# A change to a kernel

A Trainium2 kernel in raw Bass. Each change is traced through the code before it is run; then its result is given, and at the end why.

## The inputs

The reference program's inputs, by name, type and shape:

~~~text
x: float32 [32, 64, 512]
ctx_768: float32 [32, 512, 384]
mask_BxS2_bf1: bool [32, 512]
L0_xattn_Wq: float32 [512, 512]
L0_xattn_Wk: float32 [384, 512]
L0_xattn_Wv: float32 [384, 512]
L0_xattn_Wo: float32 [512, 512]
L0_attn_wq: float32 [512, 512]
L0_attn_wk: float32 [512, 512]
L0_attn_wv: float32 [512, 512]
L0_attn_wo: float32 [512, 512]
L0_ffn_w_router: float32 [512]
L0_ffn_W1: float32 [512, 2048]
L0_ffn_b1: float32 [2048]
L0_ffn_W2: float32 [2048, 512]
L0_ffn_b2: float32 [512]
~~~

## The kernel

This version passes the check below. Parts that the changes do not touch are left out, as marked.

~~~python
from contextlib import ExitStack
import numpy as np
import concourse.bass as bass
from concourse import mybir
F32 = mybir.dt.float32
F32R = mybir.dt.float32r
U8 = mybir.dt.uint8
ALU = mybir.AluOpType
ACT = mybir.ActivationFunctionType
AX_X = mybir.AxisListType.X
P = 128
HEADS = 16
BIG = 1.0e30
LN_EPS = 1e-5
class Map:
    def __init__(self, nc, start):
        self.nc, self.at = nc, (start + 63) // 64 * 64
    def __call__(self, name, shape, dt):
        size = 1 if dt == U8 else 4
        for n in shape[1:]:
            size *= n
        t = self.nc.alloc_sbuf_tensor_at(name, shape, dt, offset=self.at)
        self.at += (size + 63) // 64 * 64
        return t
def perceiver_layer(nc, x, ctxT, mask, wq, wk, wv, wo, aq, ak, av, ao, router, w1, b1, w2, b2,
                    cos_tab, sin_tab, causal, same_in, before_in, slot_in, out):
    B, SQ, D = x.shape
    _, C, SK = ctxT.shape
    HD = D // HEADS
    DT, CT, KT = D // P, C // P, SK // P
    G = B * SQ // P
    BPG = P // SQ
    CH = 4
    NCH = G // CH
    PAIRS = HEADS // 2
    SCALE = float(HD) ** -0.5
# ... lines 37 to 39 left out
    with stack:
        def sem(name):
            return stack.enter_context(nc.semaphore(name))
        s_stood = sem("stood")
        def settle(eng):
            eng.sem_inc(s_stood, 1)
        psum = stack.enter_context(nc.psum_tensor("psum", [P, 8, 512], F32))
        bank = [psum[:, i, :] for i in range(8)]
        def at_least(eng, sem, value):
            if not isinstance(value, int) or value > 0:
                eng.wait_ge(sem, value)
# ... lines 51 to 89 left out
        KK = m("KK", [P, PAIRS, SK], F32R)
        V_hl = m("V_hl", [P, 2, KT, PAIRS, 2, 2 * HD], F32R)
        prob = m("prob", [P, 2, SK], F32)
        PT = m("PT", [P, 4, KT, 2, P], F32R)
# ... lines 94 to 124 left out
        SPT = BPG * PAIRS
        AHEAD = 6
        TILES = KT + DT
        KV_ORDER = [(kind, t) for t in range(DT) for kind in "KV"]
        UPPER, LOWER = slice(0, P // 2), slice(P // 2, P)
        PRODUCTS = 3
        QUADS = SPT // 2
        def quad(m):
            return m % DT, m % QUADS // DT
        def kv_bank(k):
            return KV_bank[k % 2]
        def high_part(k):
            kind, t = KV_ORDER[k % TILES]
            return V_hl[:, (k // TILES) % 2, t, :, 0, :] if kind == "V" else k_hi[:, t % 2, :]
        def low_part(k):
            kind, t = KV_ORDER[k % TILES]
            return V_hl[:, (k // TILES) % 2, t, :, 1, :] if kind == "V" else k_lo[:, t % 2, :]
        def kv_source(k):
            b = kv_bank(k)
            return b.rearrange("p (a n) -> p a n", a=PAIRS) if KV_ORDER[k % TILES][0] == "V" else b
        def moved(g, k):
            return (g * BPG + k // TILES) * (64 * DT // 2) + k % TILES // 4 * 64
        def pt_half(j, low):
            return PT[:, j % 4, :, 1 if low else 0, :]
        def own_part(x, h, low):
            rows = slice((P // 2 if low else 0) + h * HD, (P // 2 if low else 0) + (h + 1) * HD)
            return PV_bank[x % 2][rows, 0:2 * P].rearrange("p (l h n) -> p l h n", l=2, h=2)[:, :, h, :]
        def own_place(x, h):
            rows = slice(x % 2 * 2 * HD + h * HD, x % 2 * 2 * HD + (h + 1) * HD)
            return rows, x // 4 % 2, x // 2 % 2
# ... lines 155 to 223 left out
        def act_kv(act, g, k):
            act.wait_ge(s_KV, g * SPT + k + 1)
            if KV_ORDER[k % TILES][0] == "K" and not (isinstance(g, int) and g == 0 and k < 4):
                act.wait_ge(s_kk[k // 2 % 2], moved(g, k))
            act.activation(high_part(k), kv_source(k), ACT.Copy).then_inc(s_KVh, 1)
        def dve_kv(dve, g, k):
            dve.wait_ge(s_KVh, g * SPT + k + 1)
            dve.tensor_tensor(low_part(k), kv_source(k), high_part(k).bitcast(F32), ALU.subtract).then_inc(s_KVl, 1)
        def outputs_of(j, first, tail):
            return not (first and j < 4) and not (tail and j > 3)
# ... lines 234 to 266 left out
        def dve_stats(dve, g):
            dve.wait_ge(s_x1, g + 1)
            settle(dve)
            dve.bn_stats(st1[:], tok[:, bass.ds(g - 1, 1), :].rearrange("p a n -> p (a n)")).then_inc(s3_st, 1)
            dve.wait_ge(s3_st, g)
            settle(dve)
            dve.bn_aggr(mv1[:, 0, :], st1[:]).then_inc(s3_ag, 1)
            dve.wait_ge(s3_ag, g)
            dve.tensor_reduce(mv3[:, bass.ds(g - 1, 1), :].rearrange("p a n -> p (a n)"),
                              mv1[:].rearrange("p a n -> p n a"), AX_X, ALU.max).then_inc(s3_mv, 1)
        def shifts(dve, tiles, count):
            dve.wait_ge(s3_sd, count)
            dve.reciprocal(rs3[:, tiles], rs3[:, tiles]).then_inc(s3_rs, 1)
            dve.wait_ge(s3_rs, count)
            dve.scalar_tensor_tensor(out=sh3[:, tiles], in0=mv3[:, tiles, 0], scalar=-1.0, in1=rs3[:, tiles],
                                     op0=ALU.mult, op1=ALU.mult).then_inc(s3_cu, 1)
        def layer_norm(act, t):
            act.wait_ge(s3_cu, 2 if isinstance(t, int) and t == G - 1 else 1)
            act.activation(xn3[:], tok[:, bass.ds(t, 1), :].rearrange("p a n -> p (a n)"), ACT.Identity,
                           bias=sh3[:, bass.ds(t, 1)], scale=rs3[:, bass.ds(t, 1)]).then_inc(s3_xn, 1)
# ... lines 287 to 324 left out
        def sp_context(sp, g, b, first):
            n = g * BPG + b
            if not (first and b == 0):
                sp.wait_ge(s_cx, n * 2)
            settle(sp)
            sp.dma_start(ctx_r[:], ctxT[bass.ds(n, 1), :, :].rearrange("a (t p) n -> p (a t) n", p=P))\
                .then_inc(s_raw, 16)
            if not first:
                sp.wait_ge(s_mb, n - 1)
            settle(sp)
            sp.dma_start(mask8[:, b % BPG, :], mask[bass.ds(n, 1), :].broadcast_to([P, SK])).then_inc(s_mraw[b % BPG], 16)
        def sp_keys(sp, g, k):
            sp.wait_ge(s_KVl, g * SPT + k + 1)
            t = KV_ORDER[k % TILES][1]
            settle(sp)
            for rows, part, place in ((UPPER, k_hi, KK[UPPER, 2 * t, :]), (LOWER, k_hi, KK[LOWER, 2 * t + 1, :]),
                                      (UPPER, k_lo, KK[LOWER, 2 * t, :]), (LOWER, k_lo, KK[UPPER, 2 * t + 1, :])):
                sp.dma_start(place.bitcast(F32), part[rows, t % 2, :].bitcast(F32)).then_inc(s_kk[t % 2], 16)
        def sp_queries(sp, g, b, half):
            sp.wait_ge(s_qz, (g * BPG + b) * 16 + half * 8 + 4)
            t = slice(2 * half, 2 * half + 2)
            settle(sp)
            for pl, rows, other in ((0, UPPER, LOWER), (1, LOWER, UPPER)):
                sp.dma_start(qz_h[other, pl, t, :, :].rearrange("p a b c -> p (a b c)").bitcast(F32),
                             qz_h[rows, pl, t, :, :].rearrange("p a b c -> p (a b c)").bitcast(F32))\
                    .then_inc(s_qd[half], 16)
# ... lines 351 to 407 left out
        def pool_mask(pool, g, b, first):
            n = g * BPG + b
            pool.wait_ge(s_mraw[b], g * 16 + 16)
            if not first:
                pool.wait_ge(s_mx, (n - 1) * PAIRS)
            if not (first and b == 0):
                pool.wait_ge(s_qz, n * 16)
            settle(pool)
            pool.tensor_scalar(mbias[:, b, :], mask8[:, b, :], -1.0, -BIG, ALU.add, ALU.mult).then_inc(s_mb, 1)
# ... lines 417 to 429 left out
        def pool_tile(pool, g, first=False, last=False):
            for b in range(BPG):
                if not (first and b == 0):
                    pool_mask(pool, g, b, first)
                    pool_q(pool, g, b, 0, first, last)
                if not first:
                    pool_outputs(pool, g, b * 2 - 3, (g * BPG + b) * 16 + 8)
                if not (last and b == BPG - 1):
                    pool_ctx(pool, g, b + 1, first)
                pool_q(pool, g, b, 1, first, last)
                if not (first and b == 0):
                    pool_outputs(pool, g, b * 2 - 2, (g * BPG + b) * 16 + 16)
        def tiles(eng, tile):
            tile(0, True, False)
            with eng.Fori(1, G - 1) as g:
                tile(g, False, False)
            tile(G - 1, False, True)
# ... lines 447 to 466 left out
        with nc.Block() as block:
            @block.sync
            def _(sp):
                def weights(i, r, w):
                    sp.dma_start(r[:], w.rearrange("(t p) n -> p t n", p=P)).then_inc(s_wkv[i], 16)
                def tokens(c):
                    sp.dma_start(tok[:, c * CH:(c + 1) * CH, :], xt[:, c * CH:(c + 1) * CH, :]).then_inc(s_x[c], 16)
                for t in range(CH):
                    sp.dma_start(tok[:, t, :], xt[:, t, :]).then_inc(s_x0[t], 16)
                for k in range(DT):
                    sp.dma_start(wq_r[:, k, :], wq[k * P:(k + 1) * P, :]).then_inc(s_w[k], 16)
                tokens(1)
                weights(0, wk_r, wk)
                weights(1, wv_r, wv)
                tokens(2)
                sp_context(sp, 0, 0, True)
                tokens(3)
                weights(2, wo_r, wo)
                sp_context(sp, 0, 1, True)
                sp_queries(sp, 0, 0, 0)
            @block.gpsimd
            def _(pool):
                pool.memset(ident[:], 0.0).then_inc(s_id, 1)
                pool.memset(epsb[:], LN_EPS).then_inc(s_eps, 1)
                pool.wait_ge(s_id, 1)
                pool.affine_select(out=ident[:], in_=ident[:], compare_op=ALU.not_equal, fill=1.0, base=0,
                                   pattern=[[-1, P]], channel_multiplier=1).then_inc(s_id, 1)
                pool.memset(qz_h[:].bitcast(F32), 0.0).then_inc(s_z, 1)
                pool.memset(qz_l[:].bitcast(F32), 0.0).then_inc(s_z, 1)
                def split(i, r, h, l):
                    pool.wait_ge(s_wkv[i], 16)
                    pool.tensor_scalar(h[:], r[:], 1.0, None, ALU.mult).then_inc(s_pw, 1)
                    pool.wait_ge(s_pw, 2 * i + 1)
                    pool.tensor_tensor(l[:], r[:], h[:].bitcast(F32), ALU.subtract).then_inc(s_pw, 1)
                    pool.wait_ge(s_pw, 2 * i + 2)
                for k in range(DT):
                    pool.wait_ge(s_wh, k + 1)
                    pool.tensor_tensor(wq_l[:, k, :], wq_r[:, k, :], wq_h[:, k, :].bitcast(F32),
                                       ALU.subtract).then_inc(s_wl, 1)
                    pool.wait_ge(s_wl, k + 1)
                split(0, wk_r, wk_h, wk_l)
                split(1, wv_r, wv_h, wv_l)
                pool_ctx(pool, 0, 0, True)
                pool.wait_ge(s_cx, 2)
                pool_mask(pool, 0, 0, True)
                split(2, wo_r, wo_h, wo_l)
                pool.wait_ge(s_z, 2)
                pool.wait_ge(s_qe, DT)
                pool_q(pool, 0, 0, 0, True, False)
            @block.vector
            def _(dve):
                def statistics(n):
                    c, t = n // CH, n % CH
                    dve.wait_ge(s_x[c] if c else s_x0[t], 16)
                    dve.bn_stats(stats[:, t, :], tok[:, n, :]).then_inc(s_st, 1)
                def variances(first, last):
                    for n in range(first, last):
                        dve.wait_ge(s_st, n + 1)
                        if n >= CH:
                            dve.wait_ge(s_rs, n // CH + 1)
                        dve.bn_aggr(mv[:, n % CH, :], stats[:, n % CH, :]).then_inc(s_var, 1)
                def factors(i, t):
                    dve.wait_ge(s_sd, i + 1)
                    dve.reciprocal(rstd[:, t], rstd[:, t]).then_inc(s_rc, 1)
                    dve.wait_ge(s_rc, i + 1)
                    dve.scalar_tensor_tensor(out=shift[:, t], in0=mv[:, t, 0], scalar=-1.0, in1=rstd[:, t],
                                             op0=ALU.mult, op1=ALU.mult).then_inc(s_rs, 1)
                def low(c, k):
                    dve.wait_ge(s_hi, DT * c + k + 1)
                    dve.tensor_tensor(xnT_l[:, k, :], bank[k][:], xnT_h[:, k, :].bitcast(F32),
                                      ALU.subtract).then_inc(s_lo, 1)
                statistics(0)
                statistics(1)
                variances(0, 2)
                statistics(2)
                factors(0, slice(0, 2))
                statistics(3)
                variances(2, 4)
                factors(1, slice(2, 4))
                for n in range(CH, 2 * CH):
                    statistics(n)
                for c in range(NCH):
                    low(c, 0)
                    low(c, 1)
                    if c + 1 < NCH:
                        if c >= 1:
                            for n in range(CH * (c + 1), CH * (c + 2)):
                                statistics(n)
                        variances(CH * (c + 1), CH * (c + 2))
                        factors(c + 2, slice(0, CH))
                    low(c, 2)
                    low(c, 3)
            @block.scalar
            def _(act):
                def deviation(i, last, t):
                    act.wait_ge(s_var, last)
                    act.activation(rstd[:, t], mv[:, t, 1], ACT.Sqrt, bias=epsb[:]).then_inc(s_sd, 1)
                def normalize(i, first, last):
                    act.wait_ge(s_rs, i + 1)
                    if first >= CH:
                        act.wait_ge(s_tr, DT * (first // CH))
                    for n in range(first, last):
                        t = n % CH
                        act.activation(xn[:, t, :], tok[:, n, :], ACT.Identity, bias=shift[:, t:t + 1],
                                       scale=rstd[:, t:t + 1]).then_inc(s_xn, 1)
                def high(c, k):
                    act.wait_ge(s_tr, DT * c + k + 1)
                    if c >= 1:
                        if k < DT - 1:
                            act.wait_ge(s_q, (DT - 1) * (c - 1) + k + 1)
                        else:
                            act.wait_ge(s_qm, DT * c)
                    act.activation(xnT_h[:, k, :], bank[k][:], ACT.Copy).then_inc(s_hi, 1)
                def weight(k):
                    act.wait_ge(s_w[k], 16)
                    act.activation(wq_h[:, k, :], wq_r[:, k, :], ACT.Copy).then_inc(s_wh, 1)
                act.wait_ge(s_eps, 1)
                act.activation(warm[:], epsb[:], ACT.Sqrt, bias=epsb[:])
                deviation(0, 2, slice(0, 2))
                weight(0)
                normalize(0, 0, 2)
                deviation(1, 4, slice(2, 4))
                weight(1)
                normalize(1, 2, 4)
                weight(2)
                weight(3)
                for k in range(DT):
                    high(0, k)
                for c in range(NCH):
                    if c + 1 < NCH:
                        deviation(c + 2, CH * (c + 2), slice(0, CH))
                        normalize(c + 2, CH * (c + 1), CH * (c + 2))
                        high(c + 1, 0)
                        high(c + 1, 1)
                    for mt in range(DT):
                        act.wait_ge(s_qm, DT * c + mt + 1)
                        act.activation(
                            tok[:, c * CH:(c + 1) * CH, mt * P:(mt + 1) * P],
                            bank[4 + mt][:].rearrange("p (t n) -> p t n", t=CH), ACT.Copy,
                            scale=-SCALE).then_inc(s_qe, 1)
                    if c + 1 < NCH:
                        high(c + 1, 2)
                        high(c + 1, 3)
                act.wait_ge(s_qe, DT * NCH)
            @block.tensor
            def _(pe):
                def transpose(c, k):
                    pe.wait_ge(s_xn, CH * (c + 1))
                    if c >= 1:
                        pe.wait_ge(s_lo, DT * (c - 1) + k + 1)
                    for t in range(CH):
                        ins = pe.transpose(bank[k][:, t * P:(t + 1) * P], xn[:, t, k * P:(k + 1) * P], ident[:])
                    ins.then_inc(s_tr, 1)
                pe.wait_ge(s_id, 2)
                for t in range(CH):
                    pe.wait_ge(s_xn, t + 1)
                    for k in range(DT):
                        ins = pe.transpose(bank[k][:, t * P:(t + 1) * P], xn[:, t, k * P:(k + 1) * P], ident[:])
                        if t == CH - 1:
                            ins.then_inc(s_tr, 1)
                for c in range(NCH):
                    for k in range(DT):
                        if c == 0:
                            pe.wait_ge(s_wl, k + 1)
                        pe.wait_ge(s_lo, DT * c + k + 1)
                        for mt in range(DT):
                            if c >= 1 and k == 0:
                                pe.wait_ge(s_qe, DT * (c - 1) + mt + 1)
                            for w, y in ((wq_h, xnT_h), (wq_h, xnT_l), (wq_l, xnT_h)):
                                ins = pe.matmul(bank[4 + mt][:], w[:, k, mt * P:(mt + 1) * P], y[:, k, :],
                                                start=(k == 0 and w is wq_h and y is xnT_h),
                                                stop=(k == DT - 1 and w is wq_l))
                            if k == DT - 1:
                                ins.then_inc(s_qm, 1)
                        if k < DT - 1:
                            ins.then_inc(s_q, 1)
                        if c + 1 < NCH and k >= 1:
                            transpose(c + 1, k - 1)
                    if c + 1 < NCH:
                        transpose(c + 1, DT - 1)
                pe.wait_ge(s_pw, 4)
                pe_kv(pe, 0, 0, True)
                pe_kv(pe, 0, 1, True)
        with nc.Block() as block:
            @block.sync
            def _(sp):
                for k in range(0, AHEAD, 2):
                    sp_keys(sp, 0, k)
                tiles(sp, lambda g, first, last: sp_tile(sp, g, first, last))
                sp.wait_ge(s_KV, B * TILES)
                for i, w in enumerate((aq, ak, av)):
                    sp.dma_start(raw3[:, i], w.rearrange("(t p) n -> p t n", p=P)).then_inc(s3_w[i], 16)
                for i in range(BPG):
                    rows = slice(i * SQ, (i + 1) * SQ)
                    sp.dma_start(rope[rows, 0, :], cos_tab).then_inc(s3_c, 16)
                    sp.dma_start(rope[rows, 1, :], sin_tab).then_inc(s3_c, 16)
                    sp.dma_start(cmask[rows, :, :], causal.rearrange("q (a k) -> q a k", a=1).broadcast_to([SQ, 4, SQ])).then_inc(s3_c, 16)
            @block.gpsimd
            def _(pool):
                tiles(pool, lambda g, first, last: pool_tile(pool, g, first, last))
                for i in range(-3, 0):
                    pool_outputs(pool, G, i, B * 16)
                pool.wait_ge(s_KV, B * TILES)
                pool.wait_ge(s_qz, B * 16)
                pool.wait_ge(s3_w[0], 16)
                pool.tensor_scalar(qw_h[:], raw3[:, 0], 1.0, None, ALU.mult).then_inc(s3_ws, 1)
                pool.wait_ge(s3_ws, 1)
                pool.tensor_tensor(qw_l[:], raw3[:, 0], qw_h[:].bitcast(F32), ALU.subtract).then_inc(s3_ws, 1)
                pool.wait_ge(s3_w[1], 16)
                pool.wait_ge(s3_ws, 2)
                pool.tensor_scalar(kw_h[:], raw3[:, 1], 1.0, None, ALU.mult).then_inc(s3_ws, 1)
            @block.tensor
            def _(pe):
                def tile(g, first, last):
                    for j in range(SPT):
                        pe_slot(pe, g, j, first, last)
                for k in range(2, AHEAD):
                    pe_kv(pe, 0, k, True)
                tiles(pe, tile)
                for j in (0, 1, 2, 7):
                    pe_slot(pe, G, j, tail=True)
            @block.scalar
            def _(act):
                def tile(g, first, last):
                    for j in range(SPT):
                        act_slot(act, g, j, first, last)
                for k in range(AHEAD):
                    act_kv(act, 0, k)
                tiles(act, tile)
                for j in (0, 1, 2, 3, 4):
                    act_slot(act, G, j, tail=True)
                act.wait_ge(s3_mv, G - 1)
                act.activation(rs3[:, 0:G - 1], mv3[:, 0:G - 1, 1], ACT.Sqrt, bias=epsb[:]).then_inc(s3_sd, 1)
                act.wait_ge(s_PV, G * SPT)
                layer_norm(act, 0)
            @block.vector
            def _(dve):
                def tile(g, first, last):
                    for j in range(SPT):
                        dve_slot(dve, g, j, first, last)
                dve.sem_inc(s_x1, 1)
                for k in range(AHEAD):
                    dve_kv(dve, 0, k)
                tiles(dve, tile)
                for j in (0, 1, 2, 3, 7):
                    if j == 7:
                        shifts(dve, slice(0, G - 1), 1)
                    dve_slot(dve, G, j, tail=True)
        KEEP = SQ // 2
        FF = w1.shape[0]
        ST = B * KEEP // P
# ... lines 718 to 721 left out
        same, before = m("same", [P, P], F32), m("before", [P, P], F32)
# ... lines 723 to 726 left out
        s4_st, s4_ag, s4_mv = sem("p4_st"), sem("p4_ag"), sem("p4_mv")
        s4_sd, s4_rs, s4_nm = sem("p4_sd"), sem("p4_rs"), sem("p4_nm")
        m = Map(nc, wo_at)
        kw_l = m("ak_l", [P, DT, D], F32R)
# ... lines 731 to 760 left out
        def has(t):
            return not isinstance(t, int) or 0 <= t < G
        def one_tile(t):
            return tok[:, bass.ds(t, 1), :].rearrange("p a n -> p (a n)")
        def project(pe, b, y_h, y_l, w_h, w_l):
            for k in range(DT):
                for i, (y, w) in enumerate(((y_h, w_h), (y_h, w_l), (y_l, w_h))):
                    ins = pe.matmul(b, y[:, k, :], w[:, k, :], start=(k == 0 and i == 0),
                                    stop=(k == DT - 1 and i == PRODUCTS - 1))
            return ins
        def pe_x(pe, t):
            pe.wait_ge(s3_xn, t + 1)
            for k in range(DT):
                ins = pe.transpose(bank[3][:, k * P:(k + 1) * P], xn3[:, k * P:(k + 1) * P], ident[:])
            ins.then_inc(s3_XT, 1)
        def pe3(pe, t, par, tri):
# ... lines 777 to 821 left out
            if isinstance(t, int) and t == G:
                pe.wait_ge(s4_on, 1)
                pe_spread(pe, 0)
            if has(t - 2):
                if has(t + 1):
# ... lines 827 to 860 left out
            if isinstance(t, int) and t == G:
                pe_gather(pe, 0, 0)
                pe_gather(pe, 0, 1)
                pe_transpose(pe, 0)
            if isinstance(t, int) and t == G + 1:
                pe.wait_ge(s3_od, 4 * G)
                pe_spread(pe, 1)
                pe_gather(pe, 1, 0)
                pe_gather(pe, 1, 1)
                pe_transpose(pe, 1)
        def head_rows(r):
            return slice(r * HD, (r + 1) * HD)
        def o_block(r):
            src = psum[head_rows(r), 4:8, :].rearrange("p g c -> p (g c)")
            src = src.rearrange("p (b n h q) -> p n b h q", b=BPG, n=DT, h=4)[:, :, :, r, :]
            return src, o_h[head_rows(r)], o_l[head_rows(r)]
        def p_block(h):
            return (bank[h].rearrange("p (r c q) -> p r c q", r=4, c=2),
                    pb_h[:, h].rearrange("p c r q -> p r c q"), pb_l[:, h].rearrange("p c r q -> p r c q"))
        def act_x(act, t, par):
            act.wait_ge(s3_XT, t + 1)
            at_least(act, s3_V, t - 1)
            act.activation(x3_h[:, par].rearrange("p n c -> p (n c)"), bank[3], ACT.Copy).then_inc(s3_xh, 1)
        def act3(act, t, par, tri):
            copy = lambda o, i: act.activation(o, i, ACT.Copy)
            def outputs(heads):
                for r in heads:
                    src, high, _ = o_block(r)
                    copy(high, src).then_inc(s3_oa, 1)
# ... lines 890 to 910 left out
            if isinstance(t, int) and t == G:
                act_normalize(act, 1)
            if has(t - 1):
                at_least(act, s3_PV, t - 1)
# ... lines 915 to 918 left out
            if isinstance(t, int) and t == G - 1:
                act.wait_ge(s3_V, G)
                act.wait_ge(s4_nm, 1)
                act_normalize(act, 0)
            if isinstance(t, int) and t == G:
                for f in range(EARLY):
# ... lines 925 to 937 left out
        def rotate_cos(dve, psum_bank, pool_sem, pool_count):
            at_least(dve, pool_sem, pool_count)
            p4 = psum_bank.rearrange("p (h i) -> p h i", h=HEADS)
            return dve.tensor_tensor(r_cos[:].rearrange("p (h i) -> p h i", h=HEADS), p4,
                                     rope[:, 0:1, :].broadcast_to([P, HEADS, HD]), ALU.mult)
        def rotate_sin(dve, psum_bank, e):
            swapped = psum_bank.rearrange("p (h i e) -> p h i e", h=HEADS, e=2)[:, :, :, 1 - e]
            o = r_sin[:].rearrange("p (h i e) -> p h i e", h=HEADS, e=2)[:, :, :, e]
            w = rope[:, 1:2, e::2].broadcast_to([P, HEADS, HD // 2])
            return dve.tensor_tensor(o, swapped, w, ALU.mult)
        def next_stats(dve, t):
            dve.wait_ge(s3_x, t + 1)
            settle(dve)
            dve.bn_stats(st1[:], one_tile(t)).then_inc(s4_st, 1)
            dve.wait_ge(s4_st, t + 1)
            settle(dve)
            dve.bn_aggr(mv1[:, 0, :], st1[:]).then_inc(s4_ag, 1)
            dve.wait_ge(s4_ag, t + 1)
            dve.tensor_copy(mv3[:, bass.ds(t, 1), :], mv1[:]).then_inc(s4_mv, 1)
        def act_deviations(act, tiles):
            act.wait_ge(s4_mv, tiles.stop)
            act.activation(rs3[:, tiles], mv3[:, tiles, 1], ACT.Sqrt, bias=epsb[:]).then_inc(s4_sd, 1)
        def dve_deviations(dve, tiles, done):
            dve.wait_ge(s4_sd, done + 1)
            dve.reciprocal(rs3[:, tiles], rs3[:, tiles]).then_inc(s4_rs, 1)
            dve.wait_ge(s4_rs, done + 1)
            dve.scalar_tensor_tensor(out=nmr[:, tiles], in0=mv3[:, tiles, 0], scalar=-1.0, in1=rs3[:, tiles],
                                     op0=ALU.mult, op1=ALU.mult).then_inc(s4_nm, 1)
        MOST, REST = slice(0, G - CH), slice(G - CH, G)
        def dve_x(dve, t, par):
            dve.wait_ge(s3_xh, t + 1)
            dve.tensor_tensor(x3_l[:, par].rearrange("p n c -> p (n c)"), bank[3],
                              x3_h[:, par].rearrange("p n c -> p (n c)").bitcast(F32),
                              ALU.subtract).then_inc(s3_xl, 1)
        def dve3(dve, t, par, tri):
            def outputs(tile, heads):
                for r in heads:
                    src, high, low = o_block(r)
                    dve.wait_ge(s3_oa, 4 * tile + r + 1)
                    dve.tensor_tensor(low, src, high.bitcast(F32), ALU.subtract).then_inc(s3_od, 1)
# ... lines 978 to 982 left out
            if isinstance(t, int) and t == G:
                dve.wait_ge(s4_c, 96)
                dve.wait_ge(s4_on, 1)
                dve_scores(dve, 0)
            if has(t + 1):
                dve.wait_ge(s3_Q, t + 2)
# ... lines 989 to 1019 left out
            if isinstance(t, int) and t == G:
                dve_compare(dve, 0)
                dve_one_hot(dve, 0)
            if isinstance(t, int) and t == G + 1:
                dve_scores(dve, 1)
            if has(t - 2):
                dve.wait_ge(s3_Wo, t - 1)
                dve.tensor_tensor(one_tile(t - 2), bank[2], one_tile(t - 2), ALU.add).then_inc(s3_x, 1)
                next_stats(dve, t - 2)
            if isinstance(t, int) and t == G + 1:
                dve_compare(dve, 1)
                dve_one_hot(dve, 1)
            if has(t + 2):
                dve_x(dve, t + 2, par)
# ... lines 1034 to 1063 left out
        def steps(eng, step):
            for t in range(-1, 2):
                step(eng, t, t % 2, t % 3)
            with eng.Fori(0, (G - 4) // 6) as h:
                for i in range(6):
                    step(eng, 6 * h + 2 + i, i % 2, (2 + i) % 3)
            for t in range(G - 2, G + 2):
                step(eng, t, t % 2, t % 3)
        KB = 1024
        XN = 4
# ... lines 1074 to 1080 left out
        DEEP = 4
# ... lines 1082 to 1086 left out
        xs_h = m("xs_h", [P, DT, ST * P], F32R)
        assert m.at <= wo_at
        m = Map(nc, ctx_at)
        dg = m("dg", [P, 2, CH, P], F32)
        dots = m("dots", [P, 2, D], F32)
        junk = m("junk", [P, 2 * CH, P], F32)
        oh = m("oh", [P, 2, CH, P], F32)
        s_all, w_all = m("s_all", [P, G], F32), m("w_all", [P, G], F32)
        r1, r2 = m("r1", [P, G], F32), m("r2", [P, G], F32)
        last_raw = m("w_r3", [P, 2, D], F32)
        assert m.at <= ctx_at + 24 * KB
        m = Map(nc, masks_end)
        w_r = [m(f"w_r{e}", [P, 2, D], F32) for e in range(DEEP - 1)] + [last_raw]
        assert m.at <= end2, (m.at, end2)
        s4_xn = sem("p4_xn")
        s4_s, s4_dg, s4_R, s4_eq = sem("p4_s"), sem("p4_dg"), sem("p4_R"), sem("p4_eq")
        s4_oh, s4_G, s4_T = sem("p4_oh"), sem("p4_G"), sem("p4_T")
        s4_gh, s4_gl, s4_oc, s4_tk, s4_sg = sem("p4_gh"), sem("p4_gl"), sem("p4_oc"), sem("p4_tk"), sem("p4_sg")
        SC = ST // 4
        TPC = G // SC
        s5_w = [sem(f"p5_w{i}") for i in range(DEEP)]
        s5_wh, s5_wl, s5_H, s5_Y = sem("p5_wh"), sem("p5_wl"), sem("p5_H"), sem("p5_Y")
        s5_Yt = sem("p5_Yt")
        s5_u, s5_xp = sem("p5_u"), sem("p5_xp")
        s5_g, s5_gh, s5_gl = sem("p5_g"), sem("p5_gh"), sem("p5_gl")
        s5_y, s5_Sc, s5_x, s5_out = sem("p5_y"), sem("p5_Sc"), sem("p5_x"), sem("p5_out")
        h_bank, sc_bank, y_bank = bank[0:2], bank[2:4], bank[4:8]
        EARLY = 2
        def sc_place(t, q):
            return sc_bank[t % 2] if q < SC - 1 else bank[(2, 3, 0, 1, 4, 5, 6, 7)[t % TPC]]
        def by_act(t):
            return t % TPC in (2, 5) and t // TPC == SC - 1
        def updated(t):
            return sum(by_act(i) == by_act(t) for i in range(t + 1))
        def load(sp, f, n, e):
            at_least(sp, s5_wl, n - DEEP + 1)
            settle(sp)
            sp.dma_start(w_r[e][:, 0, :], w1[bass.ds(f, 1), :, :].rearrange("a p n -> p (a n)")).then_inc(s5_w[e], 16)
            sp.dma_start(w_r[e][:, 1, :], w2[bass.ds(f, 1), :, :].rearrange("a p n -> p (a n)")).then_inc(s5_w[e], 16)
        def split_high(act, n, e):
            act.wait_ge(s5_w[e], 32 * (n // DEEP + 1) if isinstance(n, int) else (n - e) * (32 // DEEP) + 32)
            at_least(act, s5_Y, n - DEEP + 1)
            act.activation(w_h[:, e], w_r[e][:], ACT.Copy).then_inc(s5_wh, 1)
        def split_low(pool, n, e):
            pool.wait_ge(s5_wh, n + 1)
            settle(pool)
            pool.tensor_tensor(w_l[:, e], w_r[e][:], w_h[:, e].bitcast(F32), ALU.subtract).then_inc(s5_wl, 1)
        def ffn_tiles(eng, step, after):
            for q in range(SC):
                for f in range(DEEP):
                    step(f, q * FF + f, f, q)
                with eng.Fori(1, FF // DEEP - 1) as h:
                    for e in range(DEEP):
                        step(DEEP * h + e, q * FF + DEEP * h + e, e, q)
                for f in range(FF - DEEP, FF):
                    step(f, q * FF + f, f % DEEP, q)
                after(q)
        BANKS_OF = [(3, 0, 1, 3), (4, 5, 6, 7), (2, 3, 2, 3), (2, 3, 2, 3)]
        def bank4(c, i):
            return bank[BANKS_OF[c][i]]
        def act_split(act, f):
            act.wait_ge(s3_S, G)
            split_high(act, f, f)
        def dve_scores(dve, c):
            for t in range(CH):
                dve.wait_ge(s4_xn, CH * c + t + 1)
                n = CH * c + t
                at_least(dve, s4_s, n - 1)
                dve.tensor_tensor_reduce(dots[:, t % 2, :], xn4[:, c % XN, t, :], router_sb[:], 1.0, 0.0,
                                         ALU.mult, ALU.add, s_all[:, n:n + 1]).then_inc(s4_s, 1)
            dve.wait_ge(s4_s, CH * c + CH)
            if c >= 2:
                dve.wait_ge(s4_R, c - 1)
            dve.tensor_tensor(dg[:, c % 2], ident[:].rearrange("p (a n) -> p a n", a=1).broadcast_to([P, CH, P]),
                              s_all[:, c * CH:(c + 1) * CH].rearrange("p (t a) -> p t a", a=1)
                              .broadcast_to([P, CH, P]), ALU.mult).then_inc(s4_dg, 1)
        def dve_compare(dve, c):
            dve.wait_ge(s4_R, c + 1)
            for t in range(CH):
                row, own = bank4(c, 0)[:, t * P:(t + 1) * P], s_all[:, c * CH + t:c * CH + t + 1]
                dve.scalar_tensor_tensor(out=junk[:, 2 * t, :], in0=row, scalar=own, in1=same[:],
                                         op0=ALU.is_gt, op1=ALU.mult, accum_out=r1[:, CH * c + t:CH * c + t + 1]).then_inc(s4_eq, 1)
                dve.scalar_tensor_tensor(out=junk[:, 2 * t + 1, :], in0=row, scalar=own, in1=before[:],
                                         op0=ALU.is_equal, op1=ALU.mult, accum_out=r2[:, CH * c + t:CH * c + t + 1]).then_inc(s4_eq, 1)
        def dve_one_hot(dve, c):
            dve.wait_ge(s4_eq, 2 * CH * (c + 1))
            if c >= 2:
                dve.wait_ge(s4_T, c - 1)
            for t in range(CH):
                n = CH * c + t
                dve.tensor_scalar(oh[:, c % 2, t, :], slot_no[:, t % 2, :], r1[:, n:n + 1], r2[:, n:n + 1],
                                  ALU.subtract, ALU.is_equal).then_inc(s4_oh, 1)
        def dve_low(dve, c, h):
            dve.wait_ge(s4_gh, 2 * c + h + 1)
            at = slice((2 * c + h) * P, (2 * c + h + 1) * P)
            dve.tensor_tensor(xs_l[:, :, at], bank4(c, 1 + h).rearrange("p (k n) -> p k n", k=DT),
                              xs_h[:, :, at].bitcast(F32), ALU.subtract).then_inc(s4_gl, 1)
        def act_normalize(act, c):
            for t in range(CH):
                n = CH * c + t
                act.activation(xn4[:, c % XN, t, :], tok[:, n, :], ACT.Identity, bias=nmr[:, n:n + 1],
                               scale=rs3[:, n:n + 1]).then_inc(s4_xn, 1)
        def act_high(act, c, h):
            act.wait_ge(s4_G, 2 * c + h + 1)
            at = slice((2 * c + h) * P, (2 * c + h + 1) * P)
            act.activation(xs_h[:, :, at], bank4(c, 1 + h).rearrange("p (k n) -> p k n", k=DT),
                           ACT.Copy).then_inc(s4_gh, 1)
        def act_one_hots(act, c):
            act.wait_ge(s4_T, c + 1)
            act.activation(ohT[:, c * CH:(c + 1) * CH, :], bank4(c, 3).rearrange("p (k n) -> p k n", k=CH),
                           ACT.Copy).then_inc(s4_oc, 1)
        def pe_spread(pe, c):
            pe.wait_ge(s4_dg, c + 1)
            if c >= 2:
                pe.wait_ge(s4_oc, 2)
                pe.wait_ge(s4_gl, 2 * c)
            pe.matmul(bank4(c, 0), ones[:], dg[:, c % 2].rearrange("p a n -> p (a n)"), start=True, stop=True)\
                .then_inc(s4_R, 1)
        def pe_gather(pe, c, h):
            pe.wait_ge(s4_oh, CH * c + CH)
            if c >= 2:
                pe.wait_ge(s4_gl, 2 * c)
                pe.wait_ge(s4_oc, c)
            for k in range(DT):
                for e in range(2):
                    ins = pe.matmul(bank4(c, 1 + h)[:, k * P:(k + 1) * P],
                                    xn4[:, c % XN, 2 * h + e, k * P:(k + 1) * P], oh[:, c % 2, 2 * h + e, :],
                                    start=(e == 0), stop=(e == 1))
            ins.then_inc(s4_G, 1)
        def pe_transpose(pe, c):
            pe.wait_ge(s4_oh, CH * c + CH)
            if c >= 2:
                pe.wait_ge(s4_gl, 2 * c + 1)
            for t in range(CH):
                ins = pe.transpose(bank4(c, 3)[:, t * P:(t + 1) * P], oh[:, c % 2, t, :], ident[:])
            ins.then_inc(s4_T, 1)
        with nc.Block() as block:
            @block.sync
            def _(sp):
                sp.dma_start(ow_r[:], ao.rearrange("(t p) n -> p t n", p=P)).then_inc(s3_w[3], 16)
                sp.dma_start(router_sb[:], router.rearrange("(a n) -> a n", a=1).broadcast_to([P, D]))\
                    .then_inc(s4_c, 16)
                sp.dma_start(same[:], same_in).then_inc(s4_c, 16)
                sp.dma_start(before[:], before_in).then_inc(s4_c, 16)
                sp.dma_start(slot_no[:], slot_in).then_inc(s4_c, 16)
                sp.dma_start(b1_sb[:], b1).then_inc(s4_c, 16)
                sp.dma_start(b2_sb[:], b2.rearrange("(a n) -> a n", a=1).broadcast_to([P, D])).then_inc(s4_c, 16)
                for f in range(DEEP):
                    if f == DEEP - 1:
                        sp.wait_ge(s3_K, G)
                    load(sp, f, f, f)
                def store(q):
                    if q == 0:
                        return
                    for t in range(G):
                        sp.wait_ge(s5_xp if by_act(t) else s5_x, updated(t))
                        sp.dma_start(outt[:, t, :], tok[:, t, :]).then_inc(s5_out, 16)
                    sp.wait_ge(s5_out, 16 * G)
                ffn_tiles(sp, lambda f, n, e, q: None if isinstance(n, int) and n < DEEP else load(sp, f, n, e), store)
            @block.gpsimd
            def _(pool):
                pool.memset(ones[:], 1.0).then_inc(s4_on, 1)
                steps(pool, pool3)
                pool.wait_ge(s3_PV, G)
                def add(n):
                    pool.wait_ge(s4_xn, n + 1)
                    at_least(pool, s5_gl, n - 1)
                    settle(pool)
                    t = tok[:, bass.ds(n, 1), :].rearrange("p a n -> p (a n)")
                    pool.tensor_tensor(t, t, xn4_rows[:, bass.ds(n, 1), :].rearrange("p a n -> p (a n)"),
                                       ALU.add).then_inc(s4_tk, 1)
                def split(f, n, e, q):
                    split_low(pool, n, e)
                    if q == 0:
                        add(n)
                def finish(q):
                    if q < SC - 1:
                        return
                    for t in range(TPC * q, TPC * (q + 1)):
                        if by_act(t):
                            pool.wait_ge(s5_u, updated(t))
                            pool.tensor_tensor(tok[:, t, :], tok[:, t, :], hid[:, t % 2, :], ALU.add).then_inc(s5_xp, 1)
                ffn_tiles(pool, split, finish)
            @block.vector
            def _(dve):
                def low_weights(weights, h, l):
                    dve.tensor_tensor(l[:], raw3[:, weights], h[:].bitcast(F32), ALU.subtract).then_inc(s3_wd, 1)
                dve_x(dve, 0, 0)
                dve_stats(dve, G)
                shifts(dve, slice(G - 1, G), 2)
                dve.wait_ge(s3_ws, 3)
                low_weights(1, kw_h, kw_l)
                dve.wait_ge(s3_wa, 1)
                low_weights(2, vw_h, vw_l)
                dve.wait_ge(s3_wd, 2)
                dve.wait_ge(s3_c, 16 * 3 * BPG)
                steps(dve, dve3)
                dve_low(dve, 0, 0)
                dve_low(dve, 0, 1)
                dve_deviations(dve, REST, 1)
                dve_scores(dve, 2)
                dve_low(dve, 1, 0)
                dve_low(dve, 1, 1)
                dve_scores(dve, 3)
                between = {0: lambda: (dve_compare(dve, 2), dve_one_hot(dve, 2)), 1: lambda: (dve_low(dve, 2, 0), dve_low(dve, 2, 1)),
                           2: lambda: (dve_compare(dve, 3), dve_one_hot(dve, 3)), 3: lambda: (dve_low(dve, 3, 0), dve_low(dve, 3, 1))}
                def split(f, n, e, q):
                    dve.wait_ge(s5_g, n + 1)
                    at_least(dve, s5_Y, n - 1)
                    e = e % 2
                    dve.tensor_copy(hid_h[:, e, :], hid[:, e, :]).then_inc(s5_gh, 1)
                    dve.wait_ge(s5_gh, n + 1)
                    dve.tensor_tensor(hid_l[:, e, :], hid[:, e, :], hid_h[:, e, :].bitcast(F32),
                                      ALU.subtract).then_inc(s5_gl, 1)
                    if isinstance(n, int) and n in between:
                        between[n]()
                def update(q):
                    at_least(dve, s5_Sc, TPC * q)
                    for i in range(4):
                        if i < 3:
                            dve.wait_ge(s5_Yt, 3 * q + i + 1)
                        else:
                            dve.wait_ge(s5_Y, FF * (q + 1))
                        dve.tensor_tensor(y_sb[:, i, :], y_bank[i], b2_sb[:], ALU.add).then_inc(s5_y, 1)
                    if q == 0:
                        dve.wait_ge(s4_sg, 1)
                        dve.wait_ge(s4_tk, G)
                    for t in range(TPC * q, TPC * (q + 1)):
                        if by_act(t):
                            continue
                        dve.wait_ge(s5_Sc, t + 1)
                        dve.scalar_tensor_tensor(out=tok[:, t, :], in0=sc_place(t, q), scalar=w_all[:, t:t + 1],
                                                 in1=tok[:, t, :], op0=ALU.mult, op1=ALU.add).then_inc(s5_x, 1)
                ffn_tiles(dve, split, update)
            @block.scalar
            def _(act):
                act_x(act, 0, 0)
                act.wait_ge(s3_w[2], 16)
                act.activation(vw_h[:], raw3[:, 2], ACT.Copy).then_inc(s3_wa, 1)
                act.wait_ge(s3_mv, G)
                act.activation(rs3[:, G - 1:G], mv3[:, G - 1, 1:2], ACT.Sqrt, bias=epsb[:]).then_inc(s3_sd, 1)
                steps(act, act3)
                act_normalize(act, 2)
                act_high(act, 0, 0)
                act_high(act, 0, 1)
                act_one_hots(act, 0)
                act_deviations(act, REST)
                act.wait_ge(s4_nm, 2)
                act_normalize(act, 3)
                act_high(act, 1, 0)
                act_high(act, 1, 1)
                act_one_hots(act, 1)
                def weights():
                    act.wait_ge(s4_s, G)
                    act.activation(w_all[:], s_all[:], ACT.Sigmoid).then_inc(s4_sg, 1)
                between = {0: weights, 2: lambda: (act_high(act, 2, 0), act_high(act, 2, 1), act_one_hots(act, 2)),
                           3: lambda: (act_high(act, 3, 0), act_high(act, 3, 1), act_one_hots(act, 3))}
                def gelu(f, n, e, q):
                    if not (isinstance(n, int) and n >= SC * FF - EARLY):
                        split_high(act, n + EARLY, (e + EARLY) % DEEP)
                    act.wait_ge(s5_H, n + 1)
                    at_least(act, s5_gl, n - 1)
                    act.activation(hid[:, e % 2, :], h_bank[e % 2], ACT.Gelu_apprx_tanh,
                                   bias=b1_sb[:, bass.ds(f, 1)]).then_inc(s5_g, 1)
                    if isinstance(n, int) and n in between:
                        between[n]()
                def scale(q):
                    if q < SC - 1:
                        return
                    act.wait_ge(s5_gl, SC * FF)
                    for t in range(TPC * q, TPC * (q + 1)):
                        if by_act(t):
                            act.wait_ge(s5_Sc, t + 1)
                            act.activation(hid[:, t % 2, :], sc_place(t, q), ACT.Copy, scale=w_all[:, t:t + 1])\
                                .then_inc(s5_u, 1)
                ffn_tiles(act, gelu, scale)
            @block.tensor
            def _(pe):
                pe_x(pe, 0)
                steps(pe, pe3)
                pe_spread(pe, 2)
                between = {1: lambda: (pe_gather(pe, 2, 0), pe_gather(pe, 2, 1), pe_transpose(pe, 2)), 2: lambda: pe_spread(pe, 3)}
                def hidden(n, e, q):
                    pe.wait_ge(s5_wl, n + 1)
                    at_least(pe, s5_g, n - 1)
                    for k in range(DT):
                        cols = slice(q * 4 * P, (q + 1) * 4 * P)
                        for i, (w, y) in enumerate(((w_h, xs_h), (w_l, xs_h), (w_h, xs_l))):
                            ins = pe.matmul(h_bank[e % 2], w[:, e, 0, k * P:(k + 1) * P], y[:, k, cols],
                                            start=(k == 0 and i == 0), stop=(k == DT - 1 and i == PRODUCTS - 1))
                    ins.then_inc(s5_H, 1)
                def scatter(q):
                    pe.wait_ge(s4_oc, NCH)
                    for t in range(TPC * q, TPC * (q + 1)):
                        pe.wait_ge(s5_y, 4 * q + t % TPC // 2 + 1)
                        at_least(pe, s5_x, t - 1 if q < SC - 1 else TPC * q)
                        rows = slice(t % 2 * (P // 2), (t % 2 + 1) * (P // 2))
                        pe.matmul(sc_place(t, q), ohT[rows, t, :], y_sb[rows, (t % TPC) // 2, :], start=True, stop=True,
                                  tile_position=(t % 2 * (P // 2), 0)).then_inc(s5_Sc, 1)
                def step(f, n, e, q):
                    if isinstance(f, int) and f == 0:
                        if q == 0:
                            pe.wait_ge(s4_gl, 2 * NCH // SC)
                        else:
                            pe.wait_ge(s4_gl, 2 * NCH)
                        hidden(n, 0, q)
                        if q:
                            scatter(q - 1)
                    if not (isinstance(f, int) and f == FF - 1):
                        hidden(n + 1, (e + 1) % DEEP, q)
                    if isinstance(n, int) and n in between:
                        between[n]()
                    pe.wait_ge(s5_gl, n + 1)
                    for t in range(4):
                        for i, (h, w) in enumerate(((hid_h, w_h), (hid_h, w_l), (hid_l, w_h))):
                            ins = pe.matmul(y_bank[t], h[:, e % 2, t * P:(t + 1) * P], w[:, e, 1, :],
                                            start=(isinstance(f, int) and f == 0 and i == 0),
                                            stop=(isinstance(f, int) and f == FF - 1 and i == PRODUCTS - 1))
                        if isinstance(f, int) and f == FF - 1 and t < 3:
                            ins.then_inc(s5_Yt, 1)
                    ins.then_inc(s5_Y, 1)
                    if isinstance(n, int) and n == 3:
                        pe_gather(pe, 3, 0)
                        pe_gather(pe, 3, 1)
                        pe_transpose(pe, 3)
                ffn_tiles(pe, step, lambda q: scatter(q) if q == SC - 1 else None)
_INS = ["x", "ctx_768", "mask_BxS2_bf1", "L0_xattn_Wq", "L0_xattn_Wk", "L0_xattn_Wv", "L0_xattn_Wo",
        "L0_attn_wq", "L0_attn_wk", "L0_attn_wv", "L0_attn_wo", "L0_ffn_w_router", "L0_ffn_W1", "L0_ffn_b1",
        "L0_ffn_W2", "L0_ffn_b2"]
def constants(queries, hd, theta=10000.0):
    freq = np.float32(1.0) / np.float32(theta) ** (np.arange(0, hd, 2, dtype=np.float32) / np.float32(hd))
    ang = np.arange(queries, dtype=np.float32)[:, None] * freq[None, :]
    cos = np.repeat(np.cos(ang), 2, axis=1)
    sin = np.stack([-np.sin(ang), np.sin(ang)], axis=-1).reshape(queries, hd)
    seen = np.tril(np.ones((queries, queries), bool))
    token, batch = np.arange(P), np.arange(P) // queries
    same = batch[:, None] == batch[None, :]
    keep, slot = queries // 2, np.arange(P)
    mine = [(slot // keep)[None, :] == (2 * e + batch)[:, None] for e in (0, 1)]
    return {"cos": cos.astype(np.float32), "sin": sin.astype(np.float32),
            "causal": np.where(seen, 0.0, -BIG).astype(np.float32),
            "same": same.astype(np.float32),
            "before": (same & (token[None, :] < token[:, None])).astype(np.float32),
            "slot": np.stack([np.where(x, slot % keep, -1) for x in mine], axis=1).astype(np.float32)}
def kernel(**inputs):
    from concourse import bacc
    from concourse.bass_utils import run_bass_kernel_spmd
    nc = bacc.Bacc("TRN2", target_bir_lowering=False, num_devices=1)
    arrays, args = {}, []
    for name in _INS:
        a = np.ascontiguousarray(inputs[name])
        if name == "ctx_768":
            a = np.ascontiguousarray(a.transpose(0, 2, 1))
        if name == "mask_BxS2_bf1":
            a = a.view(np.uint8)
        if name == "L0_ffn_W1":
            d, f = a.shape
            a = np.ascontiguousarray(a.reshape(d // P, P, f // P, P).transpose(2, 1, 0, 3)).reshape(f // P, P, d)
        if name == "L0_ffn_W2":
            a = a.reshape(-1, P, a.shape[1])
        if name == "L0_ffn_b1":
            a = np.ascontiguousarray(a.reshape(-1, P).T)
        arrays[f"in_{name}"] = a
        args.append(nc.dram_tensor(f"in_{name}", a.shape, mybir.dt.from_np(a.dtype), kind="ExternalInput").ap())
    for name, a in constants(inputs["x"].shape[1], inputs["x"].shape[2] // HEADS).items():
        arrays[f"in_{name}"] = a
        args.append(nc.dram_tensor(f"in_{name}", a.shape, F32, kind="ExternalInput").ap())
    out = nc.dram_tensor("out", inputs["x"].shape, F32, kind="ExternalOutput").ap()
    perceiver_layer(nc, *args, out)
    r = run_bass_kernel_spmd(nc, [arrays], core_ids=[0])
    return r.results[0]["out"]
~~~

## The check

Each version is built for the chip and then run in the instruction-level simulator with its race detector on. The run must end, and the outputs must be finite and agree with the reference within bounds. A version can fail by a data race, a semaphore race, a deadlock, NaN or inf, wrong values, a read of memory that it has not written, or a refusal by the build. The simulator fills memory that was never written with NaN and refuses most reads of bytes that still belong to an earlier tile. The race detector takes semaphore waits and drains, with what follows from them, as order. Queue order serves between TensorE's matmuls and transposes, except in the row-tile case below; on another engine it does not order a compute instruction's write after an earlier compute instruction's read, whatever the distance. It also counts as data races, when nothing orders them, two engines on one PSUM bank and 32-partition quadrant, reads included; two matmuls from different row tiles of one tiling mode into one bank and quadrant; and two Pool instructions in which different Q7 cores both read or both write the same 16 partitions, the cores being counted from each operand's start partition. A wait on an engine's compute instruction covers its earlier compute instructions. Most reads of SBUF or PSUM bytes last written under another tensor's name are refused, padding included.

## Change 1, to the kernel above

~~~diff
--- before.py
+++ after.py
@@ -1284,11 +1284,11 @@
                 dve_low(dve, 0, 0)
                 dve_low(dve, 0, 1)
                 dve_deviations(dve, REST, 1)
-                dve_scores(dve, 2)
                 dve_low(dve, 1, 0)
                 dve_low(dve, 1, 1)
-                dve_scores(dve, 3)
-                between = {0: lambda: (dve_compare(dve, 2), dve_one_hot(dve, 2)), 1: lambda: (dve_low(dve, 2, 0), dve_low(dve, 2, 1)),
+                dve_scores(dve, 2)
+                between = {0: lambda: (dve_compare(dve, 2), dve_one_hot(dve, 2)),
+                           1: lambda: (dve_low(dve, 2, 0), dve_low(dve, 2, 1), dve_scores(dve, 3)),
                            2: lambda: (dve_compare(dve, 3), dve_one_hot(dve, 3)), 3: lambda: (dve_low(dve, 3, 0), dve_low(dve, 3, 1))}
                 def split(f, n, e, q):
                     dve.wait_ge(s5_g, n + 1)
@@ -1331,16 +1331,16 @@
                 act_high(act, 0, 1)
                 act_one_hots(act, 0)
                 act_deviations(act, REST)
-                act.wait_ge(s4_nm, 2)
-                act_normalize(act, 3)
                 act_high(act, 1, 0)
                 act_high(act, 1, 1)
                 act_one_hots(act, 1)
+                act.wait_ge(s4_nm, 2)
+                act_normalize(act, 3)
                 def weights():
                     act.wait_ge(s4_s, G)
                     act.activation(w_all[:], s_all[:], ACT.Sigmoid).then_inc(s4_sg, 1)
-                between = {0: weights, 2: lambda: (act_high(act, 2, 0), act_high(act, 2, 1), act_one_hots(act, 2)),
-                           3: lambda: (act_high(act, 3, 0), act_high(act, 3, 1), act_one_hots(act, 3))}
+                between = {2: lambda: (act_high(act, 2, 0), act_high(act, 2, 1), act_one_hots(act, 2)),
+                           3: lambda: (weights(), act_high(act, 3, 0), act_high(act, 3, 1), act_one_hots(act, 3))}
                 def gelu(f, n, e, q):
                     if not (isinstance(n, int) and n >= SC * FF - EARLY):
                         split_high(act, n + EARLY, (e + EARLY) % DEEP)
@@ -1364,8 +1364,7 @@
             def _(pe):
                 pe_x(pe, 0)
                 steps(pe, pe3)
-                pe_spread(pe, 2)
-                between = {1: lambda: (pe_gather(pe, 2, 0), pe_gather(pe, 2, 1), pe_transpose(pe, 2)), 2: lambda: pe_spread(pe, 3)}
+                between = {0: lambda: pe_spread(pe, 2), 1: lambda: (pe_gather(pe, 2, 0), pe_gather(pe, 2, 1), pe_transpose(pe, 2)), 2: lambda: pe_spread(pe, 3)}
                 def hidden(n, e, q):
                     pe.wait_ge(s5_wl, n + 1)
                     at_least(pe, s5_g, n - 1)
~~~

### Trace

1. Hunks in order.
   - DVE preamble: `dve_scores(dve, 2)` moves behind `dve_low(dve, 1, *)`. `dve_scores(dve, 3)` moves into `between[1]`, after `dve_low(dve, 2, 1)`. Touched: dots, s_all, dg, s4_s, s4_dg.
   - ACT: `act.wait_ge(s4_nm, 2)` and `act_normalize(act, 3)` move behind `act_one_hots(act, 1)`. `weights()` moves from n=0 to n=3, ahead of `act_high(act, 3, 0)`. Touched: xn4, s4_xn, w_all, s4_sg.
   - PE: `pe_spread(pe, 2)` moves from before the loop to `between[0]`, after hidden(0) and hidden(1). Touched: bank 2, s4_R.

2. Sizes: `BANKS_OF` has four chunks, so NCH=4, G=16, ST=8, SC=2, TPC=8. `REST` is 12:16. Step 0 on PE waits `s4_gl` for 2*4//2 = 4.

3. Does the preamble still advance? ACT runs normalize(2), high(0,*), one_hots(0), deviations, high(1,*), one_hots(1), then the s4_nm wait. DVE runs low(0,*), then `dve_deviations(dve, REST, 1)`, which waits s4_sd=2 from ACT deviations, then low(1,0), which waits s4_gh=3. ACT high(1,0) needs s4_G=3, which PE raises at t=G+1 before leaving `steps`; it does not need s4_nm. DVE issues the s4_nm increment before low(1,*). No cycle forms. scores(2) waits s4_xn 9 to 12, all from normalize(2), and s4_R=1, which is old.

4. Trip n=0. PE passes s4_gl=4, issues hidden(0) into bank 0 and hidden(1) into bank 1 (its `at_least(pe, s5_g, 0)` is skipped), then spread(2), which waits s4_dg=3, s4_oc=2 and s4_gl=4. DVE scores(2) precedes `split`, so dg arrives without PE. ACT passes one_hots(1). DVE compare(2) then waits s4_R=3, and PE issued that spread before its own `pe.wait_ge(s5_gl, n + 1)`. This closes.

5. Did hidden(0) lose protection? It used to stand behind s4_oc=2 and s4_dg=3.
   - Banks 0 and 1 were last used by gather(0,*). Their readers are act_high(0,*) and dve_low(0,*), both inside s4_gl=2. ACT work up to high(1,1) is covered too, since low(1,1) waited s4_gh=4.
   - xs columns 0:512 are chunks 0 and 1, complete at s4_gl=4.
   - Bank 7, read by `act_one_hots(act, 1)`, is first overwritten by y_bank[3] in step 0. That matmul still follows the spread, hence `pe.wait_ge(s4_oc, 2)`.

   Nothing is left open there.

6. Is bank 2 safe for spread(2)? DVE's last addition from `bank[2]` (t-2=15) precedes scores(2) on DVE, and s4_dg=3 covers it. dg[:,0] was last read by spread(0); scores(2) waits s4_R=1.

7. Trip n=1. PE issues hidden(2), then gather(2,*) (s4_oh=12 from n=0), then transpose(2), which waits s4_gl=5. That needs act_high(2,0), in ACT's n=2. ACT n=2 needs s5_Y=1 (step 0 done), s5_H=3 (hidden(2) already issued) and s5_gl=1. DVE low(2,0) and low(2,1) follow, then scores(3): s4_xn 13 to 16 come from normalize(3) before ACT's loop, s4_R=2 is old, and the s4_s waits concern its own earlier increments. It reaches s4_dg=4 without new PE work.

8. Trip n=2. PE issues hidden(3) with s5_g=2, then spread(3): s4_dg=4 and s4_gl=6 both came in DVE n=1. DVE n=2 takes s5_g=3, then compare(3) waits s4_R=4, issued before PE's s5_gl=3 wait. Bank 2 reads by act_high(2,1) and dve_low(2,1) lie behind s4_gl=6. dg[:,1] was read by spread(1), inside s4_R=2.

9. Can scores(3) collide with compare(2)? The latter reads s_all columns 8:12; the former writes 12:16. dots has its own allocation in the ctx map, and the n-1 waits order its reuse. The placements of router_sb and hid_h are left out. The printed lines do not show whether router_sb stays intact until n=1, so no fault is assumed.

10. `weights()` at n=3 waits s4_s=16, reached in DVE n=1, and no DVE or PE step before that point needs s4_sg. Readers of w_all: DVE `update(0)` waits `s4_sg` 1 before its first use. ACT's `scale(1)` comes behind s5_Sc, which follows s5_y for q=1, after DVE's s4_sg wait. The write is ordered before both.

11. Normalize(3) is later, so who reads xn4 chunk 3 or rewrites tok? Pool `add(n)` waits s4_xn n+1. PE gather(3,*) waits s4_oh=16, behind compare(3) and therefore behind scores(3)'s s4_xn=16. XN=4 means no slot is reused. No operand form is new, and lambdas keyed 0 to 3 meet integer n only.

12. No fault is found. The riskiest access is hidden(0) and step 0's y matmul running before and around the moved spread. `s4_gl` 4 closes the former and `pe.wait_ge(s4_oc, 2)` the latter. The residual risk is the unseen placement of router_sb. The forecast is a pass.

Verdict before the run: it passes the check (chance of passing: 90 in 100).

### Result

The version passed the check.

## Why change 1 passed

A near version deadlocked:

~~~text
DeadlockException: Deadlock detected!
simulate(): machine quiescent with 45 timeline(s) still parked — deadlock:
  core 0 I-4873: parked on SemWait { wait: SyncWait { sync_type: semaphore, id: 237, ant_name: Some("p5_wl"), wait_mode: sem_ge_reg, wait_value: None, wait_reg: Some("SP_tmp_4836") }, receive_overhead_ns: 0 }
  core 0 I-5229: parked on SemWait { wait: SyncWait { sync_type: semaphore, id: 236, ant_name: Some("p5_wh"), wait_mode: sem_ge_imm, wait_value: Some(4), wait_reg: None }, receive_overhead_ns: 8 }
[cut]
~~~

From that version to this one:

~~~diff
--- before.py
+++ after.py
@@ -1340,6 +1340,6 @@
                     act.wait_ge(s4_s, G)
                     act.activation(w_all[:], s_all[:], ACT.Sigmoid).then_inc(s4_sg, 1)
-                between = {0: weights, 2: lambda: (act_high(act, 2, 0), act_high(act, 2, 1), act_one_hots(act, 2)),
-                           3: lambda: (act_high(act, 3, 0), act_high(act, 3, 1), act_one_hots(act, 3))}
+                between = {2: lambda: (act_high(act, 2, 0), act_high(act, 2, 1), act_one_hots(act, 2)),
+                           3: lambda: (weights(), act_high(act, 3, 0), act_high(act, 3, 1), act_one_hots(act, 3))}
                 def gelu(f, n, e, q):
                     if not (isinstance(n, int) and n >= SC * FF - EARLY):
~~~

The place most likely to break is the wait in `weights()`. `act.wait_ge(s4_s, G)` needs 16 scores, and `dve_scores(dve, 3)`, which brings 13 to 16, now runs in DVE's `between[1]`. DVE gets there only after `dve.wait_ge(s5_g, n + 1)` with n=1, so it needs two GELUs.

In the near version ACT ran `weights` in `between[0]`, after the first GELU only. `s4_s` stood at 12 and `s5_g` at 1, so ACT and DVE waited on each other. The message fits. Two early `split_high` calls and the one in trip 0 bring `s5_wh` to 3. The parked wait for `p5_wh` 4, likely Pool's `split_low` for n=3, needs the call in ACT's trip 1. The `p5_wl` wait on an SP register is likely a later `load` held up behind it. The cut message does not show the ACT/DVE pair.

Here `3: lambda: (weights(), ...)` puts the wait after GELUs 1 to 4. DVE's trip 1 needs `s5_g` 2 and, for `dve_low(dve, 2, *)`, `s4_gh` 5 and 6 from ACT's `between[2]`. All stand earlier in ACT's queue. The first reader of `w_all` waits `s4_sg` in `update(0)`, after the loop. The rule, that a wait may not precede in its own queue what its increment depends on, comes from the code.

On a chip. No chip run of this version is shown, and a pass in the simulator leaves that open.

The trace in hindsight. The forecast was right. Step 10 reached the deciding place: "waits s4_s=16, reached in DVE n=1". It did not follow that trip back to `s5_g` 2, which ACT's trip 1 supplies, so it never showed why n=3 works where n=0 deadlocks. Steps 7 and 8 supply much of the remaining chain: `hidden` for n=2 and `s4_gl` 5 and 6. Step 12 ranked the moved spread as riskiest, while the near run points to `weights()`. Step 9 rested on left-out lines for `router_sb`; the pass settles that doubt for the simulator only.

To carry over. When work that feeds a semaphore moves into a later trip of a cross-engine loop, check each waiter's trip: everything the producer's trip needs from the waiter's engine up to the increment must stand before that wait in its queue.
